# Row-bias addition for tiles 8 onward moved from Pool arithmetic to accumulating DMAs over tile pairs, with new semaphores and a new order in the Pool program

A Trainium2 kernel in raw Bass, reviewed for correctness before it was run.

## The reference

~~~python
import numpy as np
import jax
import jax.numpy as jnp
def _softmax(x, axis=-1):
    return jax.nn.softmax(x, axis=axis)
def _gelu(x):
    return jax.nn.gelu(x, approximate=True)
def _silu(x):
    return jax.nn.silu(x)
def _sigmoid(x):
    return jax.nn.sigmoid(x)
def _layernorm(x, axis=-1, eps=1e-05):
    m = jnp.mean(x, axis=axis, keepdims=True)
    v = jnp.var(x, axis=axis, keepdims=True)
    return (x - m) / jnp.sqrt(v + eps)
def _scatter_add(tgt, idx, src, axis=0):
    return tgt.at[idx].add(src)
def _segment_sum(src, seg, n):
    return jax.ops.segment_sum(src, seg, n)
kernel_name = 'mk_cond_resid_d2_seqx_r2_54c91c'
def setup_inputs(seed: int=0):
    np.random.seed(seed)
    _w = jnp.asarray
    def _rec_inputs():
        import jax
        import jax.numpy as jnp
        _rk = jax.random.key(seed)
        x = -7.109e-05 + 0.9999 * jax.random.normal(jax.random.fold_in(_rk, 1), (8, 1024, 512), jnp.float32)
        _lenS = 1024 - jax.random.randint(jax.random.fold_in(_rk, 7), (8,), 0, max(1, 1024 // 4) + 1, jnp.int32)
        _lenS2 = 1024 - jax.random.randint(jax.random.fold_in(_rk, 8), (8,), 0, max(1, 1024 // 4) + 1, jnp.int32)
        itok_B_0_8 = jax.random.randint(jax.random.fold_in(_rk, 11), (8,), 0, 9, jnp.int32)
        itok_B_0_63 = jax.random.randint(jax.random.fold_in(_rk, 12), (8,), 0, 64, jnp.int32)
        return (x, itok_B_0_8, itok_B_0_63)
    x, itok_B_0_8, itok_B_0_63 = _rec_inputs()
    def _L0_cond_setup():
        import jax, jax.numpy as jnp
        import numpy as np
        LN_EPS = 1e-05
        key = jax.random.key(seed)
        ks = jax.random.split(key, 8)
        B, S, H, A, L = (32, 1024, 512, 128, 10)
        return {'hidden_states': jax.random.normal(ks[0], (B, S, H), dtype=jnp.float32), 'language_ids': jax.random.randint(ks[1], (B,), 0, L, dtype=jnp.int64), 'W1': jax.random.normal(ks[2], (L, H, A), dtype=jnp.float32) * (1.0 / np.sqrt(H)), 'b1': jnp.zeros((L, A), dtype=jnp.float32), 'W2': jax.random.normal(ks[3], (L, A, H), dtype=jnp.float32) * (1.0 / np.sqrt(A)), 'b2': jnp.zeros((L, H), dtype=jnp.float32), 'gamma': jnp.ones((L, H), dtype=jnp.float32), 'beta': jnp.zeros((L, H), dtype=jnp.float32)}
    _L0_cond_all = _L0_cond_setup()
    _L0_cond_in = {k: v for k, v in _L0_cond_all.items() if k in ('W1', 'b1', 'W2', 'b2', 'gamma', 'beta')}
    del _L0_cond_all
    def _L1_cond_setup():
        import jax, jax.numpy as jnp
        import numpy as np
        NUM_CATEGORIES = 64
        INPUT_DIM = 512
        HIDDEN_DIM = 512
        B = 128
        S = 64
        key = jax.random.key(seed)
        kx, kc, kw = jax.random.split(key, 3)
        x = jax.random.normal(kx, (B, S, INPUT_DIM), dtype=jnp.float32)
        cat_ids = jax.random.randint(kc, (B,), 0, NUM_CATEGORIES, dtype=jnp.int32)
        W = 0.02 * jax.random.normal(kw, (NUM_CATEGORIES, INPUT_DIM, HIDDEN_DIM), dtype=jnp.float32)
        b = jnp.zeros((NUM_CATEGORIES, HIDDEN_DIM), dtype=jnp.float32)
        return {'x': x, 'cat_ids': cat_ids, 'W': W, 'b': b}
    _L1_cond_all = _L1_cond_setup()
    _L1_cond_in = {k: v for k, v in _L1_cond_all.items() if k in ('W', 'b')}
    del _L1_cond_all
    return {'x': x, 'itok_B_0_8': itok_B_0_8, 'itok_B_0_63': itok_B_0_63, 'L0_cond_W1': _L0_cond_in['W1'], 'L0_cond_b1': _L0_cond_in['b1'], 'L0_cond_W2': _L0_cond_in['W2'], 'L0_cond_b2': _L0_cond_in['b2'], 'L0_cond_gamma': _L0_cond_in['gamma'], 'L0_cond_beta': _L0_cond_in['beta'], 'L1_cond_W': _L1_cond_in['W'], 'L1_cond_b': _L1_cond_in['b']}
def reference(x, itok_B_0_8, itok_B_0_63, L0_cond_W1, L0_cond_b1, L0_cond_W2, L0_cond_b2, L0_cond_gamma, L0_cond_beta, L1_cond_W, L1_cond_b):
    import jax
    import jax.numpy as jnp
    def _L0_cond_ref(hidden_states, language_ids, W1, b1, W2, b2, gamma, beta):
        import jax, jax.numpy as jnp
        import numpy as np
        LN_EPS = 1e-05
        w1 = W1[language_ids]
        w2 = W2[language_ids]
        h = jnp.einsum('bsh,bha->bsa', hidden_states, w1) + b1[language_ids][:, None, :]
        h = jax.nn.relu(h)
        adapted = jnp.einsum('bsa,bah->bsh', h, w2) + b2[language_ids][:, None, :]
        x = hidden_states + adapted
        mean = jnp.mean(x, axis=-1, keepdims=True)
        var = jnp.mean(jnp.square(x - mean), axis=-1, keepdims=True)
        normed = (x - mean) * jax.lax.rsqrt(var + LN_EPS)
        return normed * gamma[language_ids][:, None, :] + beta[language_ids][:, None, :]
    def _L1_cond_ref(x, cat_ids, W, b):
        import jax, jax.numpy as jnp
        import numpy as np
        NUM_CATEGORIES = 64
        INPUT_DIM = 512
        HIDDEN_DIM = 512
        B = 128
        S = 64
        selected_W = W[cat_ids]
        selected_b = b[cat_ids]
        out = jnp.einsum('bsd,bdh->bsh', x, selected_W) + selected_b[:, None, :]
        return out
    x = x + _L0_cond_ref(x, itok_B_0_8, L0_cond_W1, L0_cond_b1, L0_cond_W2, L0_cond_b2, L0_cond_gamma, L0_cond_beta)
    x = x + _L1_cond_ref(x, itok_B_0_63, L1_cond_W, L1_cond_b)
    return x
_drawn_inputs = setup_inputs
def setup_inputs(seed=0):
    import zlib
    import numpy as np
    out = dict(_drawn_inputs(seed))
    spreads = {'L0_cond_b1': (0.0, 0.1),
     'L0_cond_b2': (0.0, 0.1),
     'L0_cond_gamma': (1.0, 0.2),
     'L0_cond_beta': (0.0, 0.1),
     'L1_cond_b': (0.0, 0.1)}
    factors = {}
    for name, (base, spread) in spreads.items():
        noise = np.random.default_rng([zlib.crc32(name.encode()), seed]).standard_normal(out[name].shape)
        drawn = base * np.exp(spread * noise) if base else spread * noise
        out[name] = jnp.asarray(drawn.astype(out[name].dtype))
    for name, factor in factors.items():
        out[name] = (out[name] * factor).astype(out[name].dtype)
    return out
~~~

## The kernel before

This version passed the check below.

~~~python
from contextlib import ExitStack
import concourse.bass as bass
from concourse import mybir
P = 128
def cond_resid_kernel(nc, x_rows, x_cols, l0_ids, l1_ids, w1_all, w2_all, b2_all, b1_cols,
                      ln_cols, w_all, b_cols, out_cols):
    f32, f32r, i32 = mybir.dt.float32, mybir.dt.float32r, mybir.dt.int32
    ALU = mybir.AluOpType
    ACT = mybir.ActivationFunctionType
    ds = bass.ds
    SAMPLES = l0_ids.shape[1]
    D = x_rows.shape[1]
    A = w1_all.shape[1]
    KC = D // P
    BLOCK = KC
    NB = BLOCK * P
    TILES = x_rows.shape[0] // P
    PER = TILES // SAMPLES
    BLOCKS = TILES // BLOCK
    assert A == P and NB == 512 and D == 512 and PER == 2 * BLOCK
    EPS = 1e-05
    LOAD_COLS, LOAD_ROWS = 10, 6
    XHI, XLO, UP = 7, 6, 5
    BIAS_ROWS = 3
    DOWN = 0
    NORM = -1
    OUT = -7
    FINISH = -8
    LAST = TILES - 1 - FINISH
    PLAIN_UP, PLAIN_DOWN = 2 * PER, PER
    OPEN = 11
    WARM_UPS = 20
    def there(i):
        return 0 <= i < TILES
    def w_part(s):
        m, part = s // PER, s % PER - (3 if s // PER == 0 else 2)
        return m, part if 0 <= m < SAMPLES and -1 <= part < KC else None
    def turned(s):
        first = {1: s - 5, 2: s - 4}.get(s % BLOCK, -1)
        return (first, first + 1) if there(first) else ()
    with ExitStack() as ctx:
        def sb(name, shape, dt=f32):
            return ctx.enter_context(nc.sbuf_tensor(name, shape, dt))
        def ps(name):
            return ctx.enter_context(nc.psum_tensor(name, [P, 512], f32))
        def sem(name):
            return ctx.enter_context(nc.semaphore(name))
        XC, XR, WR, OS = 16, 8, 8, 4
        xT = sb("xT", [P, XC, NB])
        xrow = sb("xrow", [P, XR, D])
        xT_hi = sb("xT_hi", [P, KC, NB], f32r)
        xT_lo = sb("xT_lo", [P, KC, NB], f32r)
        hT = sb("hT", [P, 2, NB])
        hT_hi = sb("hT_hi", [P, 2, NB], f32r)
        hT_lo = sb("hT_lo", [P, 2, NB], f32r)
        y = sb("y", [P, WR, D])
        x1T_hi = sb("x1T_hi", [P, WR, NB], f32r)
        x1T_lo = sb("x1T_lo", [P, WR, NB], f32r)
        out_sb = sb("out_sb", [P, OS, NB])
        w1 = sb("w1", [P, 2, KC, A])
        w2 = sb("w2", [P, 2, D])
        w = sb("w", [P, KC, D])
        w1_hi = sb("w1_hi", [P, 2, KC, A], f32r)
        w1_lo = sb("w1_lo", [P, 2, KC, A], f32r)
        w2_hi = sb("w2_hi", [P, 2, D], f32r)
        w2_lo = sb("w2_lo", [P, 2, D], f32r)
        w_hi = sb("w_hi", [P, 2, KC, D], f32r)
        w_lo = sb("w_lo", [P, 2, KC, D], f32r)
        b2_rows = sb("b2_rows", [P, 2, D])
        b1 = sb("b1", [P, SAMPLES])
        gamma_beta = sb("gamma_beta", [P, SAMPLES, 2 * KC])
        b = sb("b", [P, SAMPLES, KC])
        ident = sb("ident", [P, P])
        ids0 = sb("ids0", [1, SAMPLES], i32)
        ids1 = sb("ids1", [1, SAMPLES], i32)
        eps = sb("eps", [P, 1])
        table = sb("table", [P, 1])
        stats = sb("stats", [P, WR, 6])
        mean_var = sb("mean_var", [P, WR, 2])
        std = sb("std", [P, WR])
        neg_half_var = sb("neg_half_var", [P, WR])
        rstd0 = sb("rstd0", [P, WR])
        newton = sb("newton", [P, WR])
        rstd = sb("rstd", [P, WR])
        shift = sb("shift", [P, WR])
        h_ps = [ps(f"h_ps{k}") for k in range(2)]
        down_ps = [ps(f"down_ps{k}") for k in range(2)]
        turn_ps = [ps(f"turn_ps{k}") for k in range(2)]
        out_ps = [ps(f"out_ps{k}") for k in range(2)]
        first_cols_in = [sem(f"first_cols_in{k}") for k in range(KC)]
        cols_in = [sem(f"cols_in{k}") for k in range(XC // 2)]
        rows_in = [sem(f"rows_in{k}") for k in range(XR // 2)]
        stored = [sem(f"stored{k}") for k in range(OS)]
        ids0_in, ids1_in = sem("ids0_in"), sem("ids1_in")
        w_in = sem("w_in")
        w1_in = [sem(f"w1_in{k}") for k in range(2)]
        w2_in = [sem(f"w2_in{k}") for k in range(2)]
        b2_in = [sem(f"b2_in{k}") for k in range(2)]
        b1_in = [sem(f"b1_in{m}") for m in range(SAMPLES)]
        gamma_beta_in = [sem(f"gamma_beta_in{m}") for m in range(SAMPLES)]
        b_in = [sem(f"b_in{m}") for m in range(SAMPLES)]
        up_done, down_done, turn_done, out_done = (sem(n) for n in ("up_done", "down_done", "turn_done", "out_done"))
        xhi_done, xlo_done = sem("xhi_done"), sem("xlo_done")
        relu_done, hhi_done, hlo_done = sem("relu_done"), sem("hhi_done"), sem("hlo_done")
        rowbias_done, y_done = sem("rowbias_done"), sem("y_done")
        stats_done, mean_var_done, std_done, rstd0_done, newton_done, rstd_done, shift_done, norm_done = (
            sem(n) for n in ("stats_done", "mean_var_done", "std_done", "rstd0_done", "newton_done", "rstd_done",
                             "shift_done", "norm_done"))
        merge_done, x1hi_done, x1lo_done, final_done = (
            sem(n) for n in ("merge_done", "x1hi_done", "x1lo_done", "final_done"))
        w1hi_done, w1lo_done, w2hi_done, w2lo_done, diag_done, whi_done, wlo_done = (
            sem(n) for n in ("w1hi_done", "w1lo_done", "w2hi_done", "w2lo_done", "diag_done", "whi_done", "wlo_done"))
        ident_zero, ident_done, eps_done = (sem(n) for n in ("ident_zero", "ident_done", "eps_done"))
        def wait_cols(engine, i):
            if i < KC:
                engine.wait_ge(first_cols_in[i], 16)
            else:
                pair, slots = i // 2, XC // 2
                before = 0 if pair % slots < KC // 2 else 1
                engine.wait_ge(cols_in[pair % slots], 16 * (pair // slots + before))
        block = ctx.enter_context(nc.Block())
        @block.sync
        def _(sp):
            row0 = {0: sp.value_load(l0_ids[0:1, 0:1], min_val=0, max_val=w1_all.shape[0] // D - 1)}
            row1 = {}
            def l0_row(m, rows):
                if m not in row0:
                    if m == 1:
                        sp.wait_ge(ids0_in, 16)
                    row0[m] = sp.value_load(ids0[0:1, m:m + 1], min_val=0, max_val=w1_all.shape[0] // D - 1)
                return sp.snap(row0[m] * rows)
            def l1_row(m, rows):
                if m not in row1:
                    if m == 0:
                        sp.wait_ge(ids1_in, 16)
                    row1[m] = sp.value_load(ids1[0:1, m:m + 1], min_val=0, max_val=w_all.shape[0] // D - 1)
                return sp.snap(row1[m] * rows)
            def load_w1(m):
                row = l0_row(m, D)
                if 2 <= m < 4:
                    sp.wait_ge(up_done, PER * (m - 1))
                if m >= 4:
                    sp.wait_ge(w1lo_done, m - 3)
                sp.dma_start(w1[:, m % 2], w1_all[ds(row, D), :].rearrange("(k p) a -> p k a", p=P)).then_inc(w1_in[m % 2], 16)
            def load_w2(m):
                row = l0_row(m, A)
                if m == 2:
                    sp.wait_ge(down_done, PER)
                if m >= 3:
                    sp.wait_ge(w2lo_done, m - 2)
                sp.dma_start(w2[:, m % 2], w2_all[ds(row, A), :]).then_inc(w2_in[m % 2], 16)
            def load_w(m):
                row = l1_row(m, D)
                if m >= 1:
                    sp.wait_ge(wlo_done, KC * m)
                sp.dma_start(w[:], w_all[ds(row, D), :].rearrange("(k p) n -> p k n", p=P)).then_inc(w_in, 16)
            def load_b1(m):
                row = l0_row(m, P)
                sp.dma_start(b1[:, m:m + 1], b1_cols[ds(row, P), :]).then_inc(b1_in[m], 16)
            def load_b2(m):
                row = l0_row(m, 1)
                if m >= 2:
                    sp.wait_ge(rowbias_done, PER * (m - 1))
                sp.dma_start(b2_rows[:, m % 2, :], b2_all[ds(row, 1), :].to_broadcast([P, D])
                             ).then_inc(b2_in[m % 2], 16)
            def load_gamma_beta(m):
                row = l0_row(m, P)
                sp.dma_start(gamma_beta[:, m, :], ln_cols[ds(row, P), :]).then_inc(gamma_beta_in[m], 16)
            def load_b(m):
                row = l1_row(m, P)
                sp.dma_start(b[:, m, :], b_cols[ds(row, P), :]).then_inc(b_in[m], 16)
            def load_first_cols(k):
                sp.dma_start(xT[:, k, :], x_cols[k * P:(k + 1) * P, 0:NB]).then_inc(first_cols_in[k], 16)
            def load_cols(i):
                m, half, k = i // PER, (i // BLOCK) % 2, i % KC
                if i >= XC:
                    sp.wait_ge(merge_done, i + 2 - XC)
                sp.dma_start(xT[:, i % XC:i % XC + 2, :],
                             x_cols[m * D + k * P:m * D + (k + 2) * P, half * NB:(half + 1) * NB]
                             .rearrange("(c p) n -> p c n", p=P)).then_inc(cols_in[i // 2 % (XC // 2)], 16)
            def load_rows(i):
                if i >= XR:
                    sp.wait_ge(y_done, i + 2 - XR)
                sp.dma_start(xrow[:, i % XR:i % XR + 2, :],
                             x_rows[i * P:(i + 2) * P, :].rearrange("(t p) d -> p t d", p=P)
                             ).then_inc(rows_in[i // 2 % (XR // 2)], 16)
            def store(i):
                m, half, k = i // PER, (i // BLOCK) % 2, i % KC
                sp.wait_ge(final_done, i + 1)
                sp.dma_start(out_cols[m * D + k * P:m * D + (k + 1) * P, half * NB:(half + 1) * NB],
                             out_sb[:, i % OS, :]).then_inc(stored[i % OS], 16)
            def opening():
                load_w1(0)
                load_first_cols(2)
                load_first_cols(3)
                load_w2(0)
                load_b1(0)
                load_rows(0)
                load_b2(0)
                load_cols(4)
                load_rows(2)
                load_cols(6)
                load_rows(4)
                load_w(0)
                load_gamma_beta(0)
                load_w1(1)
                load_cols(8)
                load_rows(6)
                load_cols(10)
                load_b1(1)
                load_w2(1)
                load_b2(1)
                load_cols(12)
                load_cols(14)
                load_rows(8)
                load_b(0)
                load_gamma_beta(1)
                load_w1(2)
            def step(s):
                if s % 2 == 0 and XC <= s + LOAD_COLS < TILES:
                    load_cols(s + LOAD_COLS)
                if (s + 12) % PER == 0 and 3 <= (s + 12) // PER < SAMPLES:
                    load_w1((s + 12) // PER)
                if (s + 9) % PER == 0 and 2 <= (s + 9) // PER < SAMPLES:
                    load_w2((s + 9) // PER)
                    load_b1((s + 9) // PER)
                if (s + 8) % PER == 0 and 2 <= (s + 8) // PER < SAMPLES:
                    load_b2((s + 8) // PER)
                if (s + 3) % PER == 0 and 2 <= (s + 3) // PER < SAMPLES:
                    load_gamma_beta((s + 3) // PER)
                if s % 2 == 0 and there(s + LOAD_ROWS):
                    load_rows(s + LOAD_ROWS)
                if (s + 1) % PER == 0 and 1 <= (s + 1) // PER < SAMPLES:
                    load_w((s + 1) // PER)
                if s % PER == 2 and PER <= s < TILES:
                    load_b(s // PER)
                if there(s + FINISH):
                    store(s + FINISH)
            opening()
            for s in range(4, LAST + 1):
                step(s)
            for k in range(OS):
                sp.wait_ge(stored[k], 16 * (TILES // OS))
        @block.scalar
        def _(act):
            def x_hi(i):
                wait_cols(act, i)
                if i >= PLAIN_UP + KC:
                    act.wait_ge(up_done, i - KC + 1)
                nc.scalar.copy(xT_hi[:, i % KC, :], xT[:, i % XC, :]).then_inc(xhi_done, 1)
            def w1_high(m):
                act.wait_ge(w1_in[m % 2], 16 * (m // 2 + 1))
                if m >= 4:
                    act.wait_ge(up_done, PER * (m - 1))
                nc.scalar.copy(w1_hi[:, m % 2], w1[:, m % 2]).then_inc(w1hi_done, 1)
            def w2_high(m):
                act.wait_ge(w2_in[m % 2], 16 * (m // 2 + 1))
                if m >= 3:
                    act.wait_ge(down_done, PER * (m - 1))
                nc.scalar.copy(w2_hi[:, m % 2], w2[:, m % 2]).then_inc(w2hi_done, 1)
            def w_high(m, k):
                act.wait_ge(diag_done, m + 1)
                if m >= 2:
                    act.wait_ge(out_done, PER * (m - 1))
                nc.scalar.copy(w_hi[:, m % 2, k], w[:, k]).then_inc(whi_done, 1)
            def relu(blk):
                m = blk // 2
                act.wait_ge(up_done, BLOCK * (blk + 1))
                if blk % 2 == 0:
                    act.wait_ge(b1_in[m], 16)
                if 2 <= blk < 4:
                    act.wait_ge(down_done, BLOCK * (blk - 1))
                if blk >= 4:
                    act.wait_ge(hlo_done, blk - 3)
                nc.scalar.activation(hT[:, blk % 2, :], h_ps[blk % 2][:], ACT.Relu, bias=b1[:, m:m + 1]
                                     ).then_inc(relu_done, 1)
            def h_high(blk):
                act.wait_ge(relu_done, blk + 1)
                if blk >= 4:
                    act.wait_ge(down_done, BLOCK * (blk - 1))
                nc.scalar.copy(hT_hi[:, blk % 2, :], hT[:, blk % 2, :]).then_inc(hhi_done, 1)
            def standard(i):
                r = i % WR
                act.wait_ge(mean_var_done, i + 1)
                nc.scalar.activation(std[:, r:r + 1], mean_var[:, r, 1:2], ACT.Sqrt, bias=eps[:]
                                     ).then_inc(std_done, 1)
            def normalise(i):
                r = slice(i % WR, i % WR + 1)
                act.wait_ge(shift_done, i + 1)
                nc.scalar.activation(y[:, i % WR, :], y[:, i % WR, :], ACT.Identity, bias=shift[:, r],
                                     scale=rstd[:, r]).then_inc(norm_done, 1)
            def x1_high(i):
                beta = KC + i % KC
                act.wait_ge(merge_done, i + 1)
                if i >= WR:
                    act.wait_ge(out_done, BLOCK * (i // BLOCK - 1))
                nc.scalar.activation(x1T_hi[:, i % WR, :], turn_ps[i % 2][:], ACT.Identity,
                                     bias=gamma_beta[:, i // PER, beta:beta + 1]).then_inc(x1hi_done, 1)
            def finish(i):
                act.wait_ge(out_done, i + 1)
                if i % PER == 0:
                    act.wait_ge(b_in[i // PER], 16)
                if i >= OS:
                    act.wait_ge(stored[i % OS], 16 * (i // OS))
                nc.scalar.activation(out_sb[:, i % OS, :], out_ps[i % 2][:], ACT.Identity,
                                     bias=b[:, i // PER, i % KC:i % KC + 1]).then_inc(final_done, 1)
            def opening():
                for k in range(2):
                    nc.scalar.dma_start(xT[:, k, :], x_cols[k * P:(k + 1) * P, 0:NB]).then_inc(first_cols_in[k], 16)
                nc.scalar.dma_start(ids0[:], l0_ids).then_inc(ids0_in, 16)
                nc.scalar.dma_start(ids1[:], l1_ids).then_inc(ids1_in, 16)
                act.wait_ge(eps_done, 1)
                nc.scalar.activation(table[:], eps[:], ACT.Sqrt)
                relu(0)
                standard(0)
                standard(1)
                normalise(0)
                standard(2)
                relu(1)
                normalise(1)
                standard(3)
                w_high(0, 0)
                normalise(2)
                normalise(3)
                w_high(0, 1)
                standard(4)
                w_high(0, 2)
                standard(5)
                w_high(0, 3)
                normalise(4)
                x1_high(0)
                x1_high(1)
                relu(2)
                h_high(2)
                x1_high(2)
                x1_high(3)
                normalise(5)
                standard(6)
                w2_high(1)
                standard(7)
                normalise(6)
                normalise(7)
                finish(0)
                standard(8)
                w1_high(2)
                x_hi(16)
                x1_high(4)
                x1_high(5)
                normalise(8)
                finish(1)
                x_hi(17)
                w_high(1, 0)
                standard(9)
                x1_high(6)
                x1_high(7)
                relu(3)
                h_high(3)
                finish(2)
                normalise(9)
                standard(10)
            def step(s):
                for i in turned(s):
                    x1_high(i)
                if there(s + FINISH):
                    finish(s + FINISH)
                if (s + UP) % BLOCK == BLOCK - 1 and there(s + UP):
                    relu((s + UP) // BLOCK)
                if there(s + XHI):
                    x_hi(s + XHI)
                if (s + UP) % BLOCK == BLOCK - 1 and there(s + UP):
                    h_high((s + UP) // BLOCK)
                if there(s + NORM):
                    normalise(s + NORM)
                m, part = s // PER, s % PER
                if part == 0 and m + 1 < SAMPLES:
                    w1_high(m + 1)
                if part == 4 and m + 1 < SAMPLES:
                    w2_high(m + 1)
                m, k = w_part(s)
                if k is not None and k >= 0:
                    w_high(m, k)
                if there(s + DOWN):
                    standard(s + DOWN)
            opening()
            for s in range(OPEN, LAST + 1):
                step(s)
        @block.vector
        def _(dve):
            nc.vector.memset(eps[:], EPS).then_inc(eps_done, 1)
            def add_rows(i):
                dve.wait_ge(down_done, i + 1)
                dve.wait_ge(rowbias_done, i + 1)
                if i >= WR:
                    dve.wait_ge(turn_done, BLOCK * (i // BLOCK - 1))
                nc.vector.tensor_tensor(y[:, i % WR, :], down_ps[i % 2][:], xrow[:, i % XR, :], ALU.add
                                        ).then_inc(y_done, 1)
            def statistics(i):
                dve.wait_ge(y_done, i + 1)
                nc.vector.bn_stats(stats[:, i % WR, :], y[:, i % WR, :]).then_inc(stats_done, 1)
            def mean_variance(i):
                dve.wait_ge(stats_done, i + 1)
                nc.vector.bn_aggr(mean_var[:, i % WR, :], stats[:, i % WR, :]).then_inc(mean_var_done, 1)
            def rstd_start(i):
                r = slice(i % WR, i % WR + 1)
                dve.wait_ge(std_done, i + 1)
                nc.vector.tensor_scalar(neg_half_var[:, r], mean_var[:, i % WR, 1:2], -0.5, -0.5 * EPS,
                                        ALU.mult, ALU.add)
                nc.vector.reciprocal(rstd0[:, r], std[:, r]).then_inc(rstd0_done, 1)
            def rstd_newton(i):
                r = slice(i % WR, i % WR + 1)
                dve.wait_ge(rstd0_done, i + 1)
                nc.vector.tensor_scalar(newton[:, r], neg_half_var[:, r], rstd0[:, r], rstd0[:, r],
                                        ALU.mult, ALU.mult).then_inc(newton_done, 1)
            def rstd_end(i):
                r = slice(i % WR, i % WR + 1)
                dve.wait_ge(newton_done, i + 1)
                nc.vector.tensor_scalar(rstd[:, r], newton[:, r], 1.5, rstd0[:, r], ALU.add, ALU.mult
                                        ).then_inc(rstd_done, 1)
            def mean_shift(i):
                r = slice(i % WR, i % WR + 1)
                dve.wait_ge(rstd_done, i + 1)
                nc.vector.tensor_scalar(shift[:, r], mean_var[:, i % WR, 0:1], rstd[:, r], -1.0,
                                        ALU.mult, ALU.mult).then_inc(shift_done, 1)
            def merge(i):
                gamma = i % KC
                dve.wait_ge(turn_done, i + 1)
                if i % PER == 0:
                    dve.wait_ge(gamma_beta_in[i // PER], 16)
                nc.vector.scalar_tensor_tensor(turn_ps[i % 2][:], turn_ps[i % 2][:],
                                               gamma_beta[:, i // PER, gamma:gamma + 1],
                                               xT[:, i % XC, :], ALU.mult, ALU.add).then_inc(merge_done, 1)
            def x1_low(i):
                beta = KC + i % KC
                dve.wait_ge(x1hi_done, i + 1)
                nc.vector.scalar_tensor_tensor(x1T_lo[:, i % WR, :], turn_ps[i % 2][:],
                                               gamma_beta[:, i // PER, beta:beta + 1],
                                               x1T_hi[:, i % WR, :].bitcast(f32),
                                               ALU.add, ALU.subtract).then_inc(x1lo_done, 1)
            def opening():
                add_rows(0)
                statistics(0)
                mean_variance(0)
                add_rows(1)
                for i in range(2, 5):
                    rstd_start(i - 2)
                    statistics(i - 1)
                    rstd_newton(i - 2)
                    mean_variance(i - 1)
                    rstd_end(i - 2)
                    add_rows(i)
                    mean_shift(i - 2)
                rstd_start(3)
                rstd_newton(3)
                statistics(4)
                rstd_end(3)
                mean_shift(3)
                mean_variance(4)
                add_rows(5)
                statistics(5)
                rstd_start(4)
                rstd_newton(4)
                mean_variance(5)
                rstd_end(4)
                add_rows(6)
                mean_shift(4)
                rstd_start(5)
                merge(0)
                rstd_newton(5)
                merge(1)
                rstd_end(5)
                x1_low(0)
                x1_low(1)
                mean_shift(5)
                add_rows(7)
                merge(2)
                merge(3)
                x1_low(2)
                x1_low(3)
                statistics(6)
                mean_variance(6)
                statistics(7)
                rstd_start(6)
                rstd_newton(6)
                mean_variance(7)
                rstd_end(6)
                rstd_start(7)
                rstd_newton(7)
                mean_shift(6)
                rstd_end(7)
                mean_shift(7)
                add_rows(8)
                statistics(8)
                mean_variance(8)
                merge(4)
                merge(5)
                rstd_start(8)
                rstd_newton(8)
                x1_low(4)
                rstd_end(8)
                x1_low(5)
                mean_shift(8)
                add_rows(9)
                statistics(9)
                merge(6)
                mean_variance(9)
                merge(7)
                x1_low(6)
                x1_low(7)
                rstd_start(9)
                rstd_newton(9)
                add_rows(10)
                rstd_end(9)
                statistics(10)
                mean_shift(9)
                mean_variance(10)
            def step(s):
                tiles = turned(s)
                if tiles:
                    for i in tiles:
                        merge(i)
                    if there(s + NORM):
                        rstd_start(s + NORM)
                        rstd_newton(s + NORM)
                    if there(s + DOWN):
                        add_rows(s + DOWN)
                    if there(s + NORM):
                        rstd_end(s + NORM)
                    for i in tiles:
                        x1_low(i)
                    if there(s + NORM):
                        mean_shift(s + NORM)
                    if there(s + DOWN):
                        statistics(s + DOWN)
                    if there(s + DOWN):
                        mean_variance(s + DOWN)
                    return
                if there(s + DOWN) and s % BLOCK != 0:
                    add_rows(s + DOWN)
                if there(s + NORM):
                    rstd_start(s + NORM)
                    rstd_newton(s + NORM)
                if there(s + NORM):
                    rstd_end(s + NORM)
                    mean_shift(s + NORM)
                if there(s + DOWN) and s % BLOCK == 0:
                    add_rows(s + DOWN)
                if there(s + DOWN):
                    statistics(s + DOWN)
                    mean_variance(s + DOWN)
            opening()
            for s in range(OPEN, LAST + 1):
                step(s)
        @block.gpsimd
        def _(pool):
            nc.gpsimd.memset(ident[:], 0.0).then_inc(ident_zero, 1)
            pool.wait_ge(ident_zero, 1)
            nc.gpsimd.affine_select(out=ident[:], in_=ident[:], compare_op=ALU.not_equal, fill=1.0, base=0,
                                    pattern=[[-1, P]], channel_multiplier=1).then_inc(ident_done, 1)
            def bias_rows(i):
                m = i // PER
                pool.wait_ge(rows_in[i // 2 % (XR // 2)], 16 * (i // XR + 1))
                if i % PER == 0:
                    pool.wait_ge(b2_in[m % 2], 16 * (m // 2 + 1))
                nc.gpsimd.tensor_tensor(xrow[:, i % XR, :], xrow[:, i % XR, :], b2_rows[:, m % 2, :],
                                        ALU.add).then_inc(rowbias_done, 1)
            def x_lo(i):
                pool.wait_ge(xhi_done, i - PLAIN_UP + 1)
                nc.gpsimd.tensor_tensor(xT_lo[:, i % KC, :], xT[:, i % XC, :],
                                        xT_hi[:, i % KC, :].bitcast(f32), ALU.subtract).then_inc(xlo_done, 1)
            def h_low(blk):
                pool.wait_ge(hhi_done, blk - 1)
                nc.gpsimd.tensor_tensor(hT_lo[:, blk % 2, :], hT[:, blk % 2, :],
                                        hT_hi[:, blk % 2, :].bitcast(f32), ALU.subtract).then_inc(hlo_done, 1)
            def w1_low(m):
                pool.wait_ge(w1hi_done, m - 1)
                nc.gpsimd.tensor_tensor(w1_lo[:, m % 2], w1[:, m % 2], w1_hi[:, m % 2].bitcast(f32),
                                        ALU.subtract).then_inc(w1lo_done, 1)
            def w2_low(m):
                pool.wait_ge(w2hi_done, m)
                nc.gpsimd.tensor_tensor(w2_lo[:, m % 2], w2[:, m % 2], w2_hi[:, m % 2].bitcast(f32),
                                        ALU.subtract).then_inc(w2lo_done, 1)
            def w_diagonal(m):
                pool.wait_ge(w_in, 16 * (m + 1))
                diagonal = w[:].rearrange("p k (j c) -> p (k j) c", c=P)[:, 0:KC * KC:KC + 1, :]
                nc.gpsimd.tensor_tensor(diagonal, diagonal, ident[:].unsqueeze(1).to_broadcast([P, KC, P]),
                                        ALU.add).then_inc(diag_done, 1)
            def w_low(m, k):
                pool.wait_ge(whi_done, KC * m + k + 1)
                nc.gpsimd.tensor_tensor(w_lo[:, m % 2, k], w[:, k], w_hi[:, m % 2, k].bitcast(f32),
                                        ALU.subtract).then_inc(wlo_done, 1)
            def opening():
                for i in range(6):
                    bias_rows(i)
                w_diagonal(0)
                w_low(0, 0)
                bias_rows(6)
                w_low(0, 1)
                bias_rows(7)
                w_low(0, 2)
                w_low(0, 3)
                h_low(2)
                w2_low(1)
                bias_rows(8)
                bias_rows(9)
                w1_low(2)
                x_lo(16)
                bias_rows(10)
                w_diagonal(1)
                w_low(1, 0)
                bias_rows(11)
                h_low(3)
                bias_rows(12)
                x_lo(17)
                bias_rows(13)
            def step(s):
                if OPEN + XLO < s + XLO < TILES:
                    x_lo(s + XLO)
                if there(s + BIAS_ROWS):
                    bias_rows(s + BIAS_ROWS)
                if (s + UP) % BLOCK == BLOCK - 1 and there(s + UP):
                    h_low((s + UP) // BLOCK)
                m, part = s // PER, s % PER
                if part == 0 and m + 1 < SAMPLES:
                    w1_low(m + 1)
                if part == 4 and m + 1 < SAMPLES:
                    w2_low(m + 1)
                m, k = w_part(s)
                if k == -1:
                    w_diagonal(m)
                elif k is not None:
                    w_low(m, k)
            pool.wait_ge(ident_done, 1)
            opening()
            for s in range(OPEN, TILES):
                step(s)
        @block.tensor
        def _(pe):
            def product(out, terms, first=True, last=True):
                for n, (lhsT, rhs) in enumerate(terms):
                    mm = nc.tensor.matmul(out, lhsT, rhs, start=first and n == 0,
                                          stop=last and n == len(terms) - 1)
                return mm
            def up(i):
                k, blk, m = i % KC, i // BLOCK, i // PER
                if i < PLAIN_UP:
                    wait_cols(pe, i)
                    if i % PER == 0:
                        pe.wait_ge(w1_in[m], 16)
                else:
                    pe.wait_ge(xlo_done, i - PLAIN_UP + 1)
                    if i % PER == 0:
                        pe.wait_ge(w1lo_done, m - 1)
                if k == 0 and blk >= 2:
                    pe.wait_ge(relu_done, blk - 1)
                if i < PLAIN_UP:
                    terms = [(w1[:, m, k], xT[:, i % XC, :])]
                else:
                    hi, lo = w1_hi[:, m % 2, k], w1_lo[:, m % 2, k]
                    terms = [(hi, xT_hi[:, k]), (lo, xT_hi[:, k]), (hi, xT_lo[:, k])]
                product(h_ps[blk % 2][:], terms, first=k == 0, last=k == KC - 1).then_inc(up_done, 1)
            def down(i):
                blk, m = i // BLOCK, i // PER
                rows = slice((i % BLOCK) * P, (i % BLOCK + 1) * P)
                if i < PLAIN_DOWN:
                    if i % BLOCK == 0:
                        pe.wait_ge(relu_done, blk + 1)
                    if i == 0:
                        pe.wait_ge(w2_in[0], 16)
                else:
                    if i % BLOCK == 0:
                        pe.wait_ge(hlo_done, blk - 1)
                    if i % PER == 0:
                        pe.wait_ge(w2lo_done, m)
                if i >= 2:
                    pe.wait_ge(y_done, i - 1)
                if i < PLAIN_DOWN:
                    terms = [(hT[:, blk % 2, rows], w2[:, 0, :])]
                else:
                    hi, lo = hT_hi[:, blk % 2, rows], hT_lo[:, blk % 2, rows]
                    terms = [(hi, w2_hi[:, m % 2]), (hi, w2_lo[:, m % 2]), (lo, w2_hi[:, m % 2])]
                product(down_ps[i % 2][:], terms).then_inc(down_done, 1)
            def turn(i):
                k, blk = i % KC, i // BLOCK
                if k == 0:
                    pe.wait_ge(norm_done, BLOCK * (blk + 1))
                if i >= 2 and i % 2 == 0:
                    pe.wait_ge(x1lo_done, i)
                for t in range(BLOCK):
                    mm = nc.tensor.transpose(turn_ps[i % 2][:, t * P:(t + 1) * P],
                                             y[:, (blk * BLOCK + t) % WR, k * P:(k + 1) * P], ident[:])
                mm.then_inc(turn_done, 1)
            def out(i):
                j, blk, m = i % KC, i // BLOCK, i // PER
                if i % PER == 0:
                    pe.wait_ge(wlo_done, KC * (m + 1))
                if j == 0:
                    pe.wait_ge(x1lo_done, BLOCK * (blk + 1))
                if i >= 2:
                    pe.wait_ge(final_done, i - 1)
                cols = slice(j * P, (j + 1) * P)
                terms = []
                for k in range(KC):
                    hi, lo = w_hi[:, m % 2, k, cols], w_lo[:, m % 2, k, cols]
                    x1 = (blk * BLOCK + k) % WR
                    terms += [(hi, x1T_hi[:, x1]), (lo, x1T_hi[:, x1]), (hi, x1T_lo[:, x1])]
                product(out_ps[i % 2][:], terms).then_inc(out_done, 1)
            def opening():
                for i in range(BLOCK):
                    up(i)
                down(0)
                down(1)
                up(4)
                up(5)
                down(2)
                down(3)
                up(6)
                up(7)
                down(4)
                down(5)
                up(8)
                down(6)
                up(9)
                turn(0)
                turn(1)
                up(10)
                up(11)
                down(7)
                turn(2)
                turn(3)
                up(12)
                out(0)
                up(13)
                down(8)
                out(1)
                turn(4)
                turn(5)
                up(14)
                down(9)
                out(2)
                turn(6)
                turn(7)
                up(15)
                out(3)
                down(10)
            def step(s):
                for i in turned(s):
                    turn(i)
                if there(s + DOWN):
                    down(s + DOWN)
                if there(s + UP):
                    up(s + UP)
                if there(s + OUT):
                    out(s + OUT)
            pe.wait_ge(ident_done, 1)
            for _ in range(WARM_UPS):
                nc.tensor.matmul(turn_ps[0][:, :P], ident[:], ident[:], start=True, stop=True)
            opening()
            for s in range(OPEN, TILES - OUT):
                step(s)
def kernel(x, itok_B_0_8, itok_B_0_63, L0_cond_W1, L0_cond_b1, L0_cond_W2, L0_cond_b2, L0_cond_gamma,
           L0_cond_beta, L1_cond_W, L1_cond_b):
    import numpy as np
    import concourse.bacc as bacc
    from concourse.bass_utils import run_bass_kernel_spmd
    x, W1, W2, W = (np.asarray(a) for a in (x, L0_cond_W1, L0_cond_W2, L1_cond_W))
    S, R, D = x.shape
    def columns(a):
        a = np.asarray(a)
        return a.reshape(a.shape[0], -1, P).transpose(0, 2, 1).reshape(a.shape[0] * P, -1)
    arrays = {
        "x_rows": x.reshape(S * R, D),
        "x_cols": x.transpose(0, 2, 1).reshape(S * D, R),
        "l0_ids": np.asarray(itok_B_0_8).reshape(1, S),
        "l1_ids": np.asarray(itok_B_0_63).reshape(1, S),
        "w1_all": W1.reshape(-1, W1.shape[-1]),
        "w2_all": W2.reshape(-1, D),
        "b2_all": np.asarray(L0_cond_b2),
        "b1_cols": columns(L0_cond_b1),
        "ln_cols": np.concatenate([columns(L0_cond_gamma), columns(L0_cond_beta)], axis=1),
        "w_all": W.reshape(-1, D),
        "b_cols": columns(L1_cond_b),
    }
    arrays = {n: np.ascontiguousarray(a) for n, a in arrays.items()}
    nc = bacc.Bacc("TRN2", target_bir_lowering=False, num_devices=1)
    args = [nc.dram_tensor(n, a.shape, mybir.dt.from_np(a.dtype), kind="ExternalInput").ap()
            for n, a in arrays.items()]
    out = nc.dram_tensor("out_cols", (S * D, R), mybir.dt.float32, kind="ExternalOutput").ap()
    cond_resid_kernel(nc, *args, out)
    r = run_bass_kernel_spmd(nc, [arrays], core_ids=[0])
    got = r.results[0]["out_cols"]
    return np.ascontiguousarray(got.reshape(S, D, R).transpose(0, 2, 1))
~~~

## The change

The Pool engine spends one `tensor_tensor` per row tile on adding the second bias `b2` to the residual rows. From tile `POOL_BIAS = 8` on, the change hands that addition to a DMA issued from the Pool queue. The DMA adds a broadcast of `b2_rows` onto two row tiles of `xrow` at once, and signals one `biased` semaphore per slot pair. The vector engine waits on that semaphore instead of `rowbias_done`, and `b2_rows` is reloaded against `y_done`. Pairs are issued four tiles ahead, which leaves Pool time for the high/low splits.

~~~diff
--- before.py
+++ after.py
@@ -20,16 +20,17 @@
     assert A == P and NB == 512 and D == 512 and PER == 2 * BLOCK
     EPS = 1e-05
     LOAD_COLS, LOAD_ROWS = 10, 6
     XHI, XLO, UP = 7, 6, 5
-    BIAS_ROWS = 3
+    BIAS_ROWS = 4
     DOWN = 0
     NORM = -1
     OUT = -7
     FINISH = -8
     LAST = TILES - 1 - FINISH
     PLAIN_UP, PLAIN_DOWN = 2 * PER, PER
     OPEN = 11
+    POOL_BIAS = 8
     WARM_UPS = 20
     def there(i):
         return 0 <= i < TILES
     def w_part(s):
@@ -89,8 +90,9 @@
         out_ps = [ps(f"out_ps{k}") for k in range(2)]
         first_cols_in = [sem(f"first_cols_in{k}") for k in range(KC)]
         cols_in = [sem(f"cols_in{k}") for k in range(XC // 2)]
         rows_in = [sem(f"rows_in{k}") for k in range(XR // 2)]
+        biased = [sem(f"biased{k}") for k in range(XR // 2)]
         stored = [sem(f"stored{k}") for k in range(OS)]
         ids0_in, ids1_in = sem("ids0_in"), sem("ids1_in")
         w_in = sem("w_in")
         w1_in = [sem(f"w1_in{k}") for k in range(2)]
@@ -159,9 +161,9 @@
                 sp.dma_start(b1[:, m:m + 1], b1_cols[ds(row, P), :]).then_inc(b1_in[m], 16)
             def load_b2(m):
                 row = l0_row(m, 1)
                 if m >= 2:
-                    sp.wait_ge(rowbias_done, PER * (m - 1))
+                    sp.wait_ge(y_done, PER * (m - 1))
                 sp.dma_start(b2_rows[:, m % 2, :], b2_all[ds(row, 1), :].to_broadcast([P, D])
                              ).then_inc(b2_in[m % 2], 16)
             def load_gamma_beta(m):
                 row = l0_row(m, P)
@@ -388,9 +390,13 @@
         def _(dve):
             nc.vector.memset(eps[:], EPS).then_inc(eps_done, 1)
             def add_rows(i):
                 dve.wait_ge(down_done, i + 1)
-                dve.wait_ge(rowbias_done, i + 1)
+                if i < POOL_BIAS:
+                    dve.wait_ge(rowbias_done, i + 1)
+                else:
+                    pair, slots = i // 2, XR // 2
+                    dve.wait_ge(biased[pair % slots], 16 * (pair // slots))
                 if i >= WR:
                     dve.wait_ge(turn_done, BLOCK * (i // BLOCK - 1))
                 nc.vector.tensor_tensor(y[:, i % WR, :], down_ps[i % 2][:], xrow[:, i % XR, :], ALU.add
                                         ).then_inc(y_done, 1)
@@ -562,8 +568,16 @@
                 if i % PER == 0:
                     pool.wait_ge(b2_in[m % 2], 16 * (m // 2 + 1))
                 nc.gpsimd.tensor_tensor(xrow[:, i % XR, :], xrow[:, i % XR, :], b2_rows[:, m % 2, :],
                                         ALU.add).then_inc(rowbias_done, 1)
+            def bias_pair(i):
+                m = i // PER
+                pool.wait_ge(rows_in[i // 2 % (XR // 2)], 16 * (i // XR + 1))
+                if i % PER == 0:
+                    pool.wait_ge(b2_in[m % 2], 16 * (m // 2 + 1))
+                nc.gpsimd.dma_start(xrow[:, i % XR:i % XR + 2, :],
+                                    b2_rows[:, m % 2, :].unsqueeze(1).to_broadcast([P, 2, D]),
+                                    accum_op=ALU.add).then_inc(biased[i // 2 % (XR // 2)], 16)
             def x_lo(i):
                 pool.wait_ge(xhi_done, i - PLAIN_UP + 1)
                 nc.gpsimd.tensor_tensor(xT_lo[:, i % KC, :], xT[:, i % XC, :],
                                         xT_hi[:, i % KC, :].bitcast(f32), ALU.subtract).then_inc(xlo_done, 1)
@@ -599,25 +613,23 @@
                 w_low(0, 2)
                 w_low(0, 3)
                 h_low(2)
                 w2_low(1)
-                bias_rows(8)
-                bias_rows(9)
+                bias_pair(8)
                 w1_low(2)
                 x_lo(16)
-                bias_rows(10)
+                bias_pair(10)
                 w_diagonal(1)
                 w_low(1, 0)
-                bias_rows(11)
                 h_low(3)
-                bias_rows(12)
+                bias_pair(12)
                 x_lo(17)
-                bias_rows(13)
+                bias_pair(14)
             def step(s):
                 if OPEN + XLO < s + XLO < TILES:
                     x_lo(s + XLO)
-                if there(s + BIAS_ROWS):
-                    bias_rows(s + BIAS_ROWS)
+                if there(s + BIAS_ROWS) and (s + BIAS_ROWS) % 2 == 0:
+                    bias_pair(s + BIAS_ROWS)
                 if (s + UP) % BLOCK == BLOCK - 1 and there(s + UP):
                     h_low((s + UP) // BLOCK)
                 m, part = s // PER, s % PER
                 if part == 0 and m + 1 < SAMPLES:
~~~

## The check

The check is the build for the chip, then a run in the instruction-level simulator with its race detector on. The run must end, and the outputs must be finite and agree with the reference within bounds. The ways it can end:

A. it passes
B. a data race: two accesses to the same memory (SBUF, PSUM or DRAM) that nothing orders, a PSUM bank conflict among them
C. a semaphore race: a wait that different increments can meet, or an increment or clear that is not ordered with a wait and can change what the wait sees
D. deadlock or hang: instructions wait on each other for ever, whether the build finds the cycle, the simulator stops, or the run times out
E. NaN or inf turns up in an output or on the way
F. wrong values: finite, but they differ from the reference by more than the check allows
G. a read of memory that was never written or still holds another tile's data, or an access out of bounds
H. the build refuses the kernel: no space, an operand or instruction that the hardware rules do not allow, or a check of the builder such as low-precision accumulation
I. the chip stops the program with an error

## The review, before the run

**Coverage.** `TILES` is 64, `PER` is 8, `XR` is 8. The opening runs `bias_rows` for tiles 0–7 and `bias_pair` for 8, 10, 12 and 14. Step 11 gives 15, which is odd and skipped. Steps 12, 14, … 58 give 16 … 62. Every tile gets its bias exactly once, and no pair crosses a sample because 8 is even.

**`biased` counts.** Pair 4 increments `biased[0]` to 16, and `add_rows(8)` and `add_rows(9)` wait for `16 * (4 // 4)` = 16. Pair 8 takes it to 32, and the wait is 32. The next increment of one semaphore needs `load_rows(i + 8)`, which waits for `y_done` ≥ i + 2. Both reads of the pair have passed their waits by then, so two increments are never in flight on one semaphore.

**`xrow` slots.** The order is:
- the load, then `rows_in` at `16 * (i // XR + 1)`;
- the accumulating DMA, then `biased`;
- the vector read, then `y_done`;
- the next load.

The accumulate reads and rewrites its destination, so it must be alone on those bytes. The full `rows_in` count before it and `biased` after it ensure that. For tiles 0–7 the old `rowbias_done` path holds, and `load_rows(8)` waits for `y_done` ≥ 2.

**`b2_rows` reuse.** This is the place where a stale wait would race, because issuing a DMA does not mean it has finished reading. `sp.wait_ge(y_done, PER * (m - 1))` requires every `add_rows` of sample m − 2. Each of those waited for a completed `biased`, or for `rowbias_done` when m is 2. `b2_in` is waited on at the first pair of a sample, and later pairs follow in Pool order.

**Lost ordering.** The vector engine used to pick up Pool's progress through `rowbias_done`, so other buffers might have leaned on it.
- `xT` reload waits for `merge_done`. Merge follows `turn`, and PE ran `up(i)`, which waited for `xlo_done`, before that turn.
- `xT_hi`, `w1_hi`, `w2_hi`, `hT_hi` and `w_hi` are rewritten only after `up_done`, `down_done` or `out_done` from products that waited on the matching low half.
- `w`, `w1` and `w2` reloads wait on their low-half semaphores, or on `up_done`/`down_done` for the early plain samples.

None depends on the removed edge.

**Deadlock.** `load_b2(m)` runs at SP step s = 8(m − 1) and waits for `y_done` ≥ s. `load_rows(s + 6)` in the same step waits for the same value, so SP gains no new blocking point.

Pool step s needs `load_rows(s + 4)` from SP step s − 2, hence `add_rows(s - 3)`. Its `down` and the PE work before it need `x_lo(s + 1)` from Pool step s − 5, and `h_low` from step s − 5 or earlier. Its bias pair came from Pool step s − 8.

In the opening, `bias_pair(14)` needs `y_done` ≥ 8, and `down(7)` precedes all work that uses Pool's split tiles. SP reaches that load past `load_w(1)`, whose `wlo_done` ≥ 4 comes earlier on Pool. There is no cycle.

**Build.** The Trainium skill's page "DMA: Bandwidth & Descriptors" ties accumulation to the Pool queue, which is the one used. The dtype is fp32 on both sides, so there is no cast. Both shapes are [128, 2, 512]; only the source repeats, and the destination names each element once. The broadcast form matches the one used on `ident`. SBUF allocation is unchanged at about 202 KiB per partition, under the roughly 208 KiB usable. About 90 semaphores are used.

**Numerics.** It is the same single fp32 addition, then the same vector add. Nothing is read unwritten.

**Least trusted place.** The `accum_op=ALU.add` DMA with a zero-step middle dimension is the only instruction form the kernel has not used before. Its acceptance by the builder is the one point that the code shown does not settle.

Chances: A 86%, B 4%, C 2%, D 2%, E 0.5%, F 1.5%, G 0.5%, H 3%, I 0.5%.

Forecast: A.

## The result

The version passed the check. It also gave the right result on a Trainium2 chip.

## An earlier try

An earlier version of this change deadlocked:

~~~text
DeadlockException: Deadlock detected!
simulate(): machine quiescent with 8 timeline(s) still parked — deadlock:
  core 0 I-2063: parked on SemWait { wait: SyncWait { sync_type: semaphore, id: 119, ant_name: Some("biased3"), wait_mode: sem_ge_imm, wait_value: Some(16), wait_reg: None }, receive_overhead_ns: 11 }
  core 0 I-304: parked on SemWait { wait: SyncWait { sync_type: semaphore, id: 179, ant_name: Some("final_done"), wait_mode: sem_ge_imm, wait_value: Some(8), wait_reg: None }, receive_overhead_ns: 0 }
  core 0 I-3215: parked on SemWait { wait: SyncWait { sync_type: semaphore, id: 161, ant_name: Some("xhi_done"), wait_mode: sem_ge_imm, wait_value: Some(7), wait_reg: None }, receive_overhead_ns: 35 }
  core 0 I-3217: parked on DeviceAcquire { device: Engine { engine: Pool, component: WAIT_STAGE }, role: OTHER, parts: DeviceParts { mask: 65535, mode: 0 } }
  core 0 I-3746: parked on SemWait { wait: SyncWait { sync_type: semaphore, id: 178, ant_name: Some("x1lo_done"), wait_mode: sem_ge_imm, wait_value: Some(12), wait_reg: None }, receive_overhead_ns: 12 }
[cut]
~~~

From that version to this one:

~~~diff
--- before.py
+++ after.py
@@ -623,6 +623,7 @@
                 h_low(3)
                 bias_pair(12)
                 x_lo(17)
+                bias_pair(14)
             def step(s):
                 if OPEN + XLO < s + XLO < TILES:
                     x_lo(s + XLO)
~~~

## Which parts matter

Each of these was run through the same check:

- the change without its part at lines 392 to 392 (from `dve.wait_ge(rowbias_done, i + 1)`) of the kernel before: deadlocked ("DeadlockException: Deadlock detected! / simulate(): machine quiescent with 54 timeline(s) still parked — deadlock: /   core 0 I-1936: parked on SemWait { wait: SyncWait { sync_type: semaphore, id: 166, ant_name: Some("rowbias_done"), wait_mode: sem_ge_imm, wait_value: Some(9), wait_reg: None }, receive_overhead_ns: 11 }")

## Why

**The seam between the opening and the loop.** Pool's opening is written by hand, and its loop starts at `OPEN = 11`. With `BIAS_ROWS = 4`, step 11 computes 15, which `(s + BIAS_ROWS) % 2 == 0` rejects. Step 12 computes 16. The opening must therefore issue every pair up to 14, and it does, ending with `bias_pair(14)`. In the kernel before, the opening ended at 13 and step 11 supplied 14, so the larger lead moved that boundary.

The earlier try lacked exactly that line. Tile 14 is pair 7, and `biased[pair % slots]` is `biased3` with a first value of 16, which is the wait the log prints. The next increment of `biased3` belongs to `bias_pair(22)`. `load_rows(22)` waits for `y_done` ≥ 16, which needs `add_rows(14)`. Nothing could raise the semaphore.

The other printed semaphore waits follow from code order:
- In DVE step 14, `add_rows(14)` stands after `merge(11)` and before `x1_low(10)`. `x1lo_done` therefore stays at 10, and PE waits for 12 at `out(8)` in its step 15.
- `mean_shift(13)` also stands behind `add_rows(14)`. By the code, ScalarE stops at `normalise(13)` in its step 14; that wait is not in the part of the log shown.
- ScalarE then never reaches `finish(7)` or `x_hi(22)` of step 15. SP waits at `store(7)` for `final_done` 8, and Pool at `x_lo(22)` for `xhi_done` 7.

Restoring one line made the version pass, so the explanation is well tied down.

**The vector engine's wait.** `rowbias_done` now rises eight times in all, from `bias_rows(0)` to `bias_rows(7)`. The run that kept `dve.wait_ge(rowbias_done, i + 1)` for all tiles stopped at value 9, which is `add_rows(8)`. The split at `POOL_BIAS` has to match the tile where Pool changes method.

**The accumulate on `xrow`.** The DMA reads and rewrites its destination. `pool.wait_ge(rows_in[i // 2 % (XR // 2)], 16 * (i // XR + 1))` puts the load before it. `dve.wait_ge(biased[pair % slots], 16 * (pair // slots))` puts the vector read after it, at the full count. `sp.wait_ge(y_done, i + 2 - XR)` holds the next load until both tiles are read. Because of this chain, two DMAs never count on one `biased` semaphore at once. A wait placed after the issue alone would leave the data in flight (not run).

**Reuse of `b2_rows`.** `sp.wait_ge(y_done, PER * (m - 1))` covers every read of the slot's old contents, since each `add_rows` first waited for its bias to land. Had the old `rowbias_done` wait stayed, m = 2 would need 8 and pass. m = 3 would need 16 and block SP for ever (not run).

**Numbers.** Each element still gets one fp32 addition of `b2` and then the vector add.

**What stays open.** No run removed the `load_b2` edit or Pool's waits before the DMA. The run without the vector engine's `biased` wait put the old `rowbias_done` wait back in its place and deadlocked, so it shows nothing about a race there. That each is needed for order rests on reading. The speed effect of the change is not shown.

## On a chip

The version gave the right result on a Trainium2 chip. That run shows one set of timings; order under other timings rests on the code's semaphores, because the skill page on DMA says that nothing holds an accumulating DMA's destination bytes between its read and its write.

## The review in hindsight

The forecast of A was right. The deciding step was the first paragraph: "Step 11 gives 15, which is odd and skipped", together with listing 14 among the opening's pairs. That count is exactly where the earlier try deadlocked.

The review gave its least trust to whether the builder would accept the accumulating DMA. The code shown did not settle that, and the run did. The hand-off from the opening to the loop, where the earlier try failed, it had counted correctly.

One flaw is real. Its statement "There is no cycle" followed a chain through SP, the vector engine's `add_rows`, PE and Pool. It left out ScalarE, although `x_lo` waits for `xhi_done` and the vector engine's `rstd_start` waits for `std_done`. The conclusion held, but that paragraph alone did not close it.

## What to carry to other kernels

When work changes from single tiles to pairs, or its lead over the loop changes, list the indices that a hand-written opening issues and the first index that the loop issues, and check that they meet without a gap. One missing index here stopped five engines. When a producer changes, recount every wait on the semaphore it used to raise, because a wait left on the old one can ask for a value that never comes. Around an accumulating DMA, look for a full completion count both before and after it.
